# A change to a kernel

A Trainium2 kernel in raw Bass. Each change is traced through the code before it is run; then its result is given, and at the end why.

## The inputs

The reference program's inputs, by name, type and shape:

~~~text
x: float32 [8, 256, 128]
ctx_1024: float32 [8, 256, 128]
mask_Bx1xSxS2_ik1: int32 [8, 1, 256, 256]
L0_attn_w_qkv: float32 [384, 128]
L0_attn_w_out: float32 [128, 128]
L0_attn_fc_code: float32 [1, 16, 2, 8]
L0_xattn_igate_kernel: float32 [384, 4]
L0_xattn_igate_bias: float32 [4]
L0_xattn_fgate_kernel: float32 [384, 4]
L0_xattn_fgate_bias: float32 [4]
L0_xattn_rms_scale: float32 [32]
L0_ffn_W_fc: float32 [512, 128]
L0_ffn_ln_w: float32 [512]
L0_ffn_ln_b: float32 [512]
L0_ffn_W_proj: float32 [128, 512]
L1_attn_norm_w: float32 [128]
L1_attn_norm_b: float32 [128]
L1_attn_in_w: float32 [256, 128]
L1_attn_in_b: float32 [256]
L1_attn_conv_w: float32 [128, 1, 3]
L1_attn_conv_b: float32 [128]
L1_attn_dt_w: float32 [64, 128]
L1_attn_dt_b: float32 [64]
L1_attn_b_w: float32 [64, 128]
L1_attn_b_b: float32 [64]
L1_attn_c_w: float32 [64, 128]
L1_attn_c_b: float32 [64]
L1_attn_a_log: float32 [64]
L1_attn_d: float32 [128]
L1_attn_out_w: float32 [128, 192]
L1_attn_out_b: float32 [128]
L1_xattn_Wk: float32 [128, 128]
L1_xattn_bk: float32 [128]
L1_xattn_Wq: float32 [128, 128]
L1_xattn_bq: float32 [128]
L1_xattn_Wv: float32 [128, 128]
L1_xattn_bv: float32 [128]
L1_xattn_W1: float32 [128, 512]
L1_xattn_b1: float32 [512]
L1_xattn_W2: float32 [512, 128]
L1_xattn_b2: float32 [128]
L1_ffn_W_in: float32 [21840, 128]
L1_ffn_b_in: float32 [21840]
L1_ffn_W_out: float32 [128, 21840]
L2_attn_Wq: float32 [128, 128]
L2_attn_Wk: float32 [128, 128]
L2_attn_Wv: float32 [128, 128]
L2_attn_Wo: float32 [128, 128]
L2_xattn_Wv: float32 [8, 8]
L2_xattn_Wk: float32 [8, 8]
L2_xattn_Wq: float32 [8, 8]
L2_xattn_Wo: float32 [128, 128]
L2_xattn_bo: float32 [128]
L2_ffn_router_w: float32 [128, 8]
L2_ffn_router_b: float32 [8]
L2_ffn_sw1: float32 [128, 256]
L2_ffn_sb1: float32 [256]
L2_ffn_sw2: float32 [256, 128]
L2_ffn_sb2: float32 [128]
L2_ffn_rw1: float32 [8, 128, 256]
L2_ffn_rb1: float32 [8, 256]
L2_ffn_rw2: float32 [8, 256, 128]
L2_ffn_rb2: float32 [8, 128]
L3_attn_W_dq: float32 [32, 128]
L3_attn_W_uq: float32 [128, 32]
L3_attn_W_dkv: float32 [32, 128]
L3_attn_W_uk: float32 [128, 32]
L3_attn_W_uv: float32 [128, 32]
L3_attn_W_o: float32 [128, 128]
L3_xattn_Wq1: float32 [128, 128]
L3_xattn_Wk1: float32 [128, 128]
L3_xattn_Wv1: float32 [128, 128]
L3_xattn_Wq2: float32 [128, 128]
L3_xattn_Wk2: float32 [128, 128]
L3_xattn_Wv2: float32 [128, 128]
L3_xattn_fc1_w: float32 [128, 128]
L3_xattn_fc1_b: float32 [128]
L3_xattn_fc2_w: float32 [128, 128]
L3_xattn_fc2_b: float32 [128]
L3_xattn_ln1_g: float32 [128]
L3_xattn_ln1_b: float32 [128]
L3_xattn_ln2_g: float32 [128]
L3_xattn_ln2_b: float32 [128]
L3_xattn_ln3_g: float32 [128]
L3_xattn_ln3_b: float32 [128]
L3_ffn_w_ln1: float32 [128]
L3_ffn_Wq: float32 [128, 1024]
L3_ffn_Wkva: float32 [128, 48]
L3_ffn_Wkvb: float32 [16, 512]
L3_ffn_Wo: float32 [1024, 128]
L3_ffn_w_ln2: float32 [128]
L3_ffn_Wgate: float32 [128, 8]
L3_ffn_expert_bias: float32 [8]
L3_ffn_Wg: float32 [8, 128, 64]
L3_ffn_Wu: float32 [8, 128, 64]
L3_ffn_Wd: float32 [8, 64, 128]
L3_ffn_sWg: float32 [1, 128, 64]
L3_ffn_sWu: float32 [1, 128, 64]
L3_ffn_sWd: float32 [1, 64, 128]
~~~

## The kernel

This version passes the check below. Parts that the changes do not touch are left out, as marked.

~~~python
from contextlib import ExitStack
import numpy as np
import concourse.bass as bass
from concourse import mybir
F32 = mybir.dt.float32
BF16 = mybir.dt.bfloat16
I32 = mybir.dt.int32
U32 = mybir.dt.uint32
ALU = mybir.AluOpType
ACT = mybir.ActivationFunctionType
AX = mybir.AxisListType
P = 128
B = 8
T = 256
D = 128
NT = B * T // P
TILES = 4
COLS = TILES * P
TURNS = NT // TILES
SEQS = TILES * P // T
HALVES = T // P
LN_EPS = 1e-5
class Chain:
    def __init__(self, eng, sem, turn=0, per_turn=0):
        self.eng, self.sem, self.base, self.per_turn, self.n = eng, sem, turn * per_turn, per_turn, 0
    def __call__(self, step):
        self.n += 1
        step.then_inc(self.sem, 1)
        self.eng.wait_ge(self.sem, self.base + self.n)
    def end(self):
        assert self.n == self.per_turn, f"{self.sem} counts {self.n} steps in a turn"
# ... lines 32 to 35 left out
def measure_tokens(nc, g, name, load_next):
    with ExitStack() as ctx:
        used = g.semaphores
        g.semaphores = []
        sem = lambda n: g.semaphore(nc, ctx, name + "_" + n)
# ... lines 41 to 63 left out
        last = v.tensor_scalar(dst[:, j, :], tiles_of(g.x, t, j), g.moments[:, n, 0:1].rearrange("p n o -> p (n o)"),
                               g.rstd[:, n], ALU.subtract, ALU.mult)
# ... lines 66 to 68 left out
        last = v.bn_stats(g.x_stats[:, bass.ds(t * TILES + j, 1), :].rearrange("p n s -> p (n s)"), tiles_of(g.x, t, j))
    return last
def layer0_attention(nc, g, w):
    HEAD, CODES = 8, 2
    SCALE = HEAD ** -0.5
    with ExitStack() as ctx:
        sb = lambda n, s, d=F32: ctx.enter_context(nc.sbuf_tensor("a0_" + n, s, d))
        ps = lambda n, s, d=F32: ctx.enter_context(nc.psum_tensor("a0_" + n, s, d))
        sem = lambda n: g.semaphore(nc, ctx, "a0_" + n)
# ... lines 78 to 95 left out
        ps_o = ps("ps_o", [P, TILES, D])
        steps, mixed, w_made, w_ready = sem("steps"), sem("mixed"), sem("w_made"), sem("w_ready")
        xn_ready, xT_made, xnT_ready = sem("xn_ready"), sem("xT_made"), sem("xnT_ready")
        qkv_made, q0_ready, max_ready = sem("qkv_made"), sem("q0_ready"), sem("max_ready")
# ... lines 100 to 189 left out
def layer0_mlstm(nc, g, w):
    NH, HD = 4, 32
    V1 = HD + 1
    WIDE = T + P
    with ExitStack() as ctx:
        sb = lambda n, s, d=F32: ctx.enter_context(nc.sbuf_tensor("x0_" + n, s, d))
        ps = lambda n, s, d=F32: ctx.enter_context(nc.psum_tensor("x0_" + n, s, d))
        sem = lambda n: g.semaphore(nc, ctx, "x0_" + n)
# ... lines 198 to 214 left out
        ps_o = ps("ps_o", [P, 512])
        out_of = ps_o[:, 0:HALVES * NH * V1].rearrange("p (j h d) -> p j h d", j=HALVES, h=NH)
        cols_ps = ps_t[:, 0:TILES * 2 * NH].rearrange("p (j k h) -> p j k h", j=TILES, k=2)
        steps, v_ready = sem("steps"), sem("v_ready")
# ... lines 219 to 350 left out
        def _(a):
            a.wait_ge(g.loaded["L0_xattn"], 16)
            with a.Fori(0, TURNS) as t:
# ... lines 354 to 366 left out
                for s in range(SEQS):
                    a.wait_ge(masked, t * SEQS + s + 1)
                    for h in range(NH):
                        for half, part in enumerate((slice(0, T), slice(T, WIDE))):
                            last = a.activation(decay[:, h, part], decay[:, h, part], ACT.Exp,
                                                bias=cols[:, s * HALVES + half, 0, h:h + 1])
# ... lines 373 to 376 left out
def layer0_ternary_ffn(nc, g, w):
    HID = 512
    CHUNKS = HID // P
    with ExitStack() as ctx:
        sb = lambda n, s, d=F32: ctx.enter_context(nc.sbuf_tensor("f0_" + n, s, d))
        ps = lambda n, s, d=F32: ctx.enter_context(nc.psum_tensor("f0_" + n, s, d))
        sem = lambda n: g.semaphore(nc, ctx, "f0_" + n)
# ... lines 384 to 392 left out
        ps_o = ps("ps_o", [P, TILES, D])
        prep, totals_made, w_ready = sem("prep"), sem("totals_made"), sem("w_ready")
# ... lines 395 to 399 left out
        steps = sem("steps")
# ... lines 401 to 477 left out
        def _(a):
# ... lines 479 to 486 left out
            with a.Fori(0, TURNS) as t:
                a.wait_ge(out_made, t)
                for c in range(CHUNKS):
                    a.wait_ge(hT_made, t * CHUNKS + c + 1)
                    a.activation(hT[:, c, :], ps_h[:, c, :], ACT.Identity, scale=w["ln_w"][:, c:c + 1],
                                 bias=w["ln_b"][:, c:c + 1]).then_inc(hT_ready, 1)
def layer1_state_space(nc, g, w):
    S = 64
    PAD = T + 2
    with ExitStack() as ctx:
        sb = lambda n, s, d=F32: ctx.enter_context(nc.sbuf_tensor("a1_" + n, s, d))
        ps = lambda n, s, d=F32: ctx.enter_context(nc.psum_tensor("a1_" + n, s, d))
        sem = lambda n: g.semaphore(nc, ctx, "a1_" + n)
# ... lines 500 to 508 left out
        ps_o = ps("ps_o", [P, TILES, D])
        prep, steps, rate_exp, act_steps = sem("prep"), sem("steps"), sem("rate_exp"), sem("act_steps")
        moments_ready, root_ready, x_ready, w_ready = sem("moments_ready"), sem("root_ready"), sem("x_ready"), sem("w_ready")
# ... lines 512 to 603 left out
        def _(a):
# ... lines 605 to 610 left out
            with a.Fori(0, TURNS) as t:
# ... lines 612 to 617 left out
                a.activation(proj[:, :, 1:T + 1], ps_x[:, :].rearrange("p (s t) -> p s t", s=SEQS), ACT.Identity,
                             bias=w["in_b"][:, 0:1]).then_inc(proj_ready, 1)
# ... lines 620 to 634 left out
def attention16(nc, g, w, name, tag, scale, from_x, causal, values_from_x=False, tail=None):
    NH, HD = 16, 8
# ... lines 637 to 642 left out
    WIDE = T + P if causal else 2 * T
    PAIRS = NH // 2
# ... lines 645 to 648 left out
    with ExitStack() as ctx:
        sb = lambda n, s, d=F32: ctx.enter_context(nc.sbuf_tensor(tag + n, s, d))
        ps = lambda n, s, d=F32: ctx.enter_context(nc.psum_tensor(tag + n, s, d))
        sem = lambda n: g.semaphore(nc, ctx, tag + n)
# ... lines 653 to 656 left out
        queries, keys = sb("queries", [P, PAIRS, COLS], BF16), sb("keys", [P, PAIRS, COLS], BF16)
        zeros, ones16 = sb("zeros", [P, T], BF16), sb("ones16", [P, T], BF16)
        values = sb("values", [P, TILES, D])
        v_ones = sb("v_ones", [P, TILES, NH, V1])
        minus_max = sb("minus_max", [P, SEQS, HALVES, NH])
# ... lines 662 to 665 left out
        mixed = sb("mixed", [P, TILES, NH, HD])
# ... lines 667 to 675 left out
        ps_s = ps("ps_s", [P, 4, 512])
        ps_o = ps("ps_o", [P, 512])
        ps_y = ps("ps_y", [P, TILES, D])
        out_of = ps_o[:, 0:HALVES * NH * V1].rearrange("p (j h d) -> p j h d", j=HALVES, h=NH)
# ... lines 680 to 684 left out
        mixT_made, mixT_ready, y_made, added, steps = (
# ... lines 686 to 747 left out
        def _(v):
# ... lines 749 to 786 left out
            def turn(t, more):
# ... lines 788 to 791 left out
                def shift_rows(s):
                    v.wait_ge(max_made, t * SEQS + s + 1)
                    v.wait_ge(rows_ready[s], t * ROW_DMAS * 16)
                    rows = ps_t[0:NH, cols(s)]
# ... lines 796 to 843 left out
        def _(pe):
# ... lines 845 to 873 left out
            def turn(t, more):
# ... lines 875 to 877 left out
                def score_pair(s, p):
# ... lines 879 to 881 left out
                    at = s * T
# ... lines 883 to 1034 left out
def layer3_latent_attention(nc, g, w):
    with ExitStack() as ctx:
        sb = lambda n, s, d=F32: ctx.enter_context(nc.sbuf_tensor("a3_" + n, s, d))
        sem = lambda n: g.semaphore(nc, ctx, "a3_" + n)
        wide, narrow, values = sb("wide", [P, P]), sb("narrow", [32, P]), sb("v_eff", [32, P])
        w_q, w_k, w_v = sb("w_q", [P, P]), sb("w_k", [P, P]), sb("w_v", [P, P])
# ... lines 1041 to 1070 left out
def layer2_attention(nc, g, w):
    SCALE = D ** -0.5
    WIDE = T + P
    with ExitStack() as ctx:
        sb = lambda n, s, d=F32: ctx.enter_context(nc.sbuf_tensor("a2_" + n, s, d))
        ps = lambda n, s, d=F32: ctx.enter_context(nc.psum_tensor("a2_" + n, s, d))
        sem = lambda n: g.semaphore(nc, ctx, "a2_" + n)
# ... lines 1078 to 1080 left out
        minus_max, sums, inverse = sb("minus_max", [P, TILES]), sb("sums", [P, TILES]), sb("inverse", [P, TILES])
        probs, probsT = sb("probs", [P, TILES, T]), sb("probsT", [P, SEQS, WIDE])
        ps_t, ps_qk, ps_v = ps("ps_t", [P, COLS]), ps("ps_qk", [P, 2, COLS]), ps("ps_v", [P, TILES, D])
        ps_s, ps_pT = ps("ps_s", [P, TILES, T]), ps("ps_pT", [P, SEQS, 512])
        (w_made, w_ready, xn_ready, xT_made, xnT_ready, qkv_made, qk_ready, v_ready, scored, max_ready, exped,
         pT_made, pT_ready, y_made, added, steps) = (
            sem(n) for n in ("w_made", "w_ready", "xn_ready", "xT_made", "xnT_ready", "qkv_made", "qk_ready", "v_ready",
                             "scored", "max_ready", "exped", "pT_made", "pT_ready", "y_made", "added", "steps"))
        block = ctx.enter_context(nc.Block())
        @block.vector
        def _(v):
            v.wait_ge(g.loaded["L2_attn"], 16)
            v.tensor_copy(ident16[:, :], g.ident)
            v.tensor_copy(mask16[:, :], w["mask"])
            v.wait_ge(w_made, 1)
            v.tensor_copy(w_vo[:, :], ps_t[:, 0:D]).then_inc(w_ready, 1)
            with v.Fori(0, TURNS) as t:
# ... lines 1098 to 1101 left out
                v.tensor_copy(values[:, :, :], ps_v[:, :, :]).then_inc(v_ready, 1)
                v.wait_ge(scored, t + 1)
# ... lines 1104 to 1107 left out
                v.tensor_scalar(minus_max[:, :], minus_max[:, :], -SCALE, None, ALU.mult).then_inc(max_ready, 1)
                v.wait_ge(exped, t + 1)
# ... lines 1110 to 1119 left out
        def _(pe):
            pe.wait_ge(g.loaded["L2_attn"], 16)
            pe.matmul(ps_t[:, 0:D], w["wvT"], w["wo"], start=True, stop=True).then_inc(w_made, 1)
            pe.wait_ge(w_ready, 1)
            with pe.Fori(0, TURNS) as t:
# ... lines 1125 to 1143 left out
                last.then_inc(scored, 1)
                pe.wait_ge(exped, t + 1)
# ... lines 1146 to 1148 left out
                last.then_inc(pT_made, 1)
                pe.wait_ge(pT_ready, t + 1)
                pe.wait_ge(v_ready, t + 1)
# ... lines 1152 to 1158 left out
        def _(a):
            with a.Fori(0, TURNS) as t:
                a.wait_ge(xT_made, t + 1)
                a.wait_ge(qkv_made, t)
                a.activation(xnT[:, :], ps_t[:, :], ACT.Copy).then_inc(xnT_ready, 1)
                a.wait_ge(qkv_made, t + 1)
                a.activation(qk[:, :, :], ps_qk[:, :, :], ACT.Copy).then_inc(qk_ready, 1)
                a.wait_ge(max_ready, t + 1)
                for j in range(TILES):
                    n = (j % HALVES + 1) * P
                    last = a.activation(probs[:, j, 0:n], ps_s[:, j, 0:n], ACT.Exp, scale=SCALE,
                                        bias=minus_max[:, j:j + 1], accum_out=sums[:, j:j + 1])
                last.then_inc(exped, 1)
                a.wait_ge(pT_made, t + 1)
                a.activation(probsT[:, :, :], ps_pT[:, :, 0:WIDE], ACT.Copy).then_inc(pT_ready, 1)
# ... lines 1174 to 1177 left out
        last = v.max(top[:, j, :], probs[:, j, 0:E])
# ... lines 1179 to 1182 left out
        last = v.match_replace(rest[:, j, :], top[:, j, :], probs[:, j, :], -2.0)
# ... lines 1184 to 1186 left out
TOP_TWO_STEPS = 5
def layer2_experts(nc, g, w):
    E, CH = 8, 2
    ITEMS = E + 1
    CHUNKS = ITEMS * CH
    with ExitStack() as ctx:
        sb = lambda n, s, d=F32: ctx.enter_context(nc.sbuf_tensor("f2_" + n, s, d))
        ps = lambda n, s, d=F32: ctx.enter_context(nc.psum_tensor("f2_" + n, s, d))
        sem = lambda n: g.semaphore(nc, ctx, "f2_" + n)
# ... lines 1196 to 1202 left out
        ps_h, ps_y = ps("ps_h", [P, 2, COLS]), ps("ps_y", [P, 2, TILES, D])
        (xn_ready, xT_made, xnT_ready, routed, shifted, exped, chosen_ready, chosenT_made, chosenT_ready,
         up_made, gelu_ready, down_made, added, steps, padded) = (
            sem(n) for n in ("xn_ready", "xT_made", "xnT_ready", "routed", "shifted", "exped", "chosen_ready",
# ... lines 1207 to 1210 left out
        def _(v):
            v.memset(probs[:, :, E:E + 6], -1.0).then_inc(padded, 1)
            v.wait_ge(padded, 1)
            with v.Fori(0, TURNS) as t:
# ... lines 1215 to 1220 left out
                v.wait_ge(exped, t + 1)
# ... lines 1222 to 1285 left out
        def _(a):
            a.wait_ge(g.loaded["L2_ffn"], 16)
            with a.Fori(0, TURNS) as t:
                a.wait_ge(xT_made, t + 1)
                a.wait_ge(up_made, t * CHUNKS)
                a.activation(xnT[:, :], ps_t[:, :], ACT.Copy).then_inc(xnT_ready, 1)
                a.wait_ge(shifted, t + 1)
                a.activation(probs[:, :, 0:E], probs[:, :, 0:E], ACT.Exp).then_inc(exped, 1)
                for i in range(CHUNKS):
                    a.wait_ge(up_made, t * CHUNKS + i + 1)
                    a.wait_ge(down_made, t * ITEMS + max(i // CH - 1, 0))
                    a.activation(hT[:, i % 4, :], ps_h[:, i % 2, :], ACT.Gelu, bias=w["b1"][:, i:i + 1]).then_inc(gelu_ready, 1)
                    if i == 12:
                        a.wait_ge(chosenT_made, t + 1)
                        a.activation(chosenT[:, :], ps_t[0:E, :], ACT.Copy).then_inc(chosenT_ready, 1)
def layer3_block(nc, g, w):
# ... lines 1302 to 1304 left out
    with ExitStack() as ctx:
        sb = lambda n, s, d=F32: ctx.enter_context(nc.sbuf_tensor("x3_" + n, s, d))
        ps = lambda n, s, d=F32: ctx.enter_context(nc.psum_tensor("x3_" + n, s, d))
        sem = lambda n: g.semaphore(nc, ctx, "x3_" + n)
# ... lines 1309 to 1313 left out
        mask = sb("mask", [P, SEQS, HALVES, T])
        scores, probsT = sb("scores", [P, TILES, T]), sb("probsT", [P, SEQS, 512])
        minus_max, sums, inverse = sb("minus_max", [P, TILES]), sb("sums", [P, TILES]), sb("inverse", [P, TILES])
# ... lines 1317 to 1319 left out
        ps_s, ps_pT = ps("ps_s", [P, TILES, T]), ps("ps_pT", [P, SEQS, 512])
        (tokens_ready, tT_made, tT_ready, src_ready, qkv_made, qk_ready, v_ready, scored, counted, count_made,
         max_ready, exped, pT_made, pT_ready, z_made, var_ready, rstd_ready, h_made, h_ready, y_made, added,
         steps, pool_steps, const_ready) = (
            sem(n) for n in ("tokens_ready", "tT_made", "tT_ready", "src_ready", "qkv_made", "qk_ready", "v_ready",
# ... lines 1325 to 1343 left out
        def _(v):
            v.wait_ge(g.loaded["L3_xattn"], 16)
            def attend(t, step, which):
                v.wait_ge(qkv_made, t * 2 + which + 1)
                v.tensor_copy(values[:, :, :], ps_v[:, :, :]).then_inc(v_ready, 1)
                v.wait_ge(scored, t * 2 + which + 1)
                first = ps_s[0:1, :, :].rearrange("p (s j) k -> p s j k", s=SEQS)[:, :, 0, :]
                step(v.tensor_scalar(nonzero[:, :, :], first, 0.0, None, ALU.not_equal))
                v.tensor_reduce(count[:, :], nonzero[:, :, :], AX.X, ALU.add).then_inc(counted, 1)
                v.wait_ge(count_made, t * 2 + which + 1)
# ... lines 1354 to 1365 left out
                v.tensor_scalar(minus_max[:, :], minus_max[:, :], -SCALE, None, ALU.mult).then_inc(max_ready, 1)
                v.wait_ge(exped, t * 2 + which + 1)
                step(v.reciprocal(inverse[:, :], sums[:, :]))
                v.wait_ge(z_made, t * 2 + which + 1)
# ... lines 1370 to 1389 left out
            with v.Fori(0, TURNS) as t:
# ... lines 1391 to 1393 left out
                for which in (SELF, CROSS):
                    attend(t, step, which)
                    layer_norm(t, step, which).then_inc(tokens_ready, 1)
                    v.wait_ge(tokens_ready, t * 3 + which + 2)
# ... lines 1398 to 1407 left out
        def _(pe):
            pe.wait_ge(g.loaded["L3_xattn"], 16)
            def transpose(t, k):
                pe.wait_ge(tokens_ready, t * 3 + k + 1)
                for j in range(TILES):
                    last = pe.transpose(ps_t[:, j * P:(j + 1) * P], tokens[:, j, :], g.ident)
                last.then_inc(tT_made, 1)
                pe.wait_ge(tT_ready, t * 3 + k + 1)
            def attend(t, which):
# ... lines 1417 to 1424 left out
                pe.wait_ge(qk_ready, t * 2 + which + 1)
# ... lines 1426 to 1428 left out
                last.then_inc(scored, 1)
                pe.wait_ge(counted, t * 2 + which + 1)
                pe.matmul(ps_t[:, 0:SEQS], g.ones[0:1, 0:P], count[:, :], start=True, stop=True).then_inc(count_made, 1)
                pe.wait_ge(exped, t * 2 + which + 1)
# ... lines 1433 to 1437 left out
                last.then_inc(pT_made, 1)
                pe.wait_ge(pT_ready, t * 2 + which + 1)
                pe.wait_ge(v_ready, t * 2 + which + 1)
# ... lines 1441 to 1459 left out
        def _(a):
            with a.Fori(0, TURNS) as t:
                for k in range(3):
                    a.wait_ge(tT_made, t * 3 + k + 1)
                    a.activation(tokensT[:, :], ps_t[:, :], ACT.Copy).then_inc(tT_ready, 1)
# ... lines 1465 to 1467 left out
                    a.activation(qk[:, :, :], ps_qk[:, :, :], ACT.Copy).then_inc(qk_ready, 1)
                    a.wait_ge(max_ready, t * 2 + k + 1)
                    for j in range(TILES):
                        last = a.activation(scores[:, j, :], scores[:, j, :], ACT.Exp, scale=SCALE,
                                            bias=minus_max[:, j:j + 1], accum_out=sums[:, j:j + 1])
                    last.then_inc(exped, 1)
                    a.wait_ge(pT_made, t * 2 + k + 1)
                    pT = ps_pT[:, :, :].rearrange("p s (h k) -> p s h k", h=HALVES)
                    to = probsT[:, :, :].rearrange("p s (h k) -> p s h k", h=HALVES)
                    if k == SELF:
                        a.activation(to[:, :, 0, :], pT[:, :, 0, :], ACT.Copy)
                        a.activation(to[:, :, 1, P:T], pT[:, :, 1, P:T], ACT.Copy).then_inc(pT_ready, 1)
                    else:
                        a.activation(probsT[:, :, :], ps_pT[:, :, :], ACT.Copy).then_inc(pT_ready, 1)
TREES, FAN, DEPTH = 4, 4, 5
# ... lines 1483 to 1485 left out
WIDTHS = [TREES * FAN ** (d + 1) for d in range(DENSE)]
ROW = 2 * FAN * D + FAN
def layer1_trees(nc, g, w):
# ... lines 1489 to 1493 left out
    ITEMS = LOW * TILES
    FOLDED = TREES * FAN // 2
    with ExitStack() as ctx:
        sb = lambda n, s, d=F32: ctx.enter_context(nc.sbuf_tensor("f1_" + n, s, d))
        ps = lambda n, s, d=F32: ctx.enter_context(nc.psum_tensor("f1_" + n, s, d))
        sem = lambda n: g.semaphore(nc, ctx, "f1_" + n)
# ... lines 1500 to 1507 left out
        rows = sb("rows", [P, TILES, TREES, ROW])
        product = sb("product", [P, 2, TREES * FAN, D])
        ps_t, ps_in, ps_o = ps("ps_t", [P, COLS]), ps("ps_in", [P, 3, 512]), ps("ps_o", [P, TILES, 512])
# ... lines 1511 to 1520 left out
        ps_flat = ps_in[:, :, :].rearrange("p b n -> p (b n)")
# ... lines 1522 to 1538 left out
        def _(v):
# ... lines 1540 to 1553 left out
            with v.Fori(0, TURNS) as t:
# ... lines 1555 to 1557 left out
                for j in range(TILES):
# ... lines 1559 to 1561 left out
                    for d in range(DENSE):
                        at = slice(level_at[d], level_at[d] + WIDTHS[d])
# ... lines 1564 to 1609 left out
                def use(n):
# ... lines 1611 to 1616 left out
                    v.tensor_tensor(product[:, n % 2, :, :].rearrange("p (r f) d -> p r f d", f=FAN),
                                    rows[:, j, :, FAN * D:2 * FAN * D].rearrange("p r (f d) -> p r f d", f=FAN),
                                    low_act[:, q, :].rearrange("p r (f o) -> p r f o", o=1)
                                    .broadcast_to([P, TREES, FAN, D]), ALU.mult).then_inc(rows_used, 1)
# ... lines 1621 to 1623 left out
                point(0, slice(0, Q)).then_inc(index_ready, TILES)
# ... lines 1625 to 1630 left out
                v.tensor_tensor(tiles_of(g.x, t), tiles_of(g.x, t), ps_o[:, :, 0:D], ALU.add).then_inc(added, 1)
# ... lines 1632 to 1635 left out
        def _(pe):
            pe.wait_ge(g.loaded["L1_ffn"], 16)
            with pe.Fori(0, TURNS) as t:
# ... lines 1639 to 1662 left out
                for n in range(ITEMS):
                    pe.wait_ge(product_ready, t * ITEMS + n + 1)
                    for k in range(FOLDED):
                        last = pe.matmul(ps_o[:, n % TILES, 0:D], g.ident, product[:, n % 2, k, :], start=False,
# ... lines 1667 to 1669 left out
        def _(a):
            with a.Fori(0, TURNS) as t:
                a.wait_ge(xT_made, t + 1)
                a.activation(xnT[:, :], ps_t[:, :], ACT.Copy).then_inc(xnT_ready, 1)
                for j in range(TILES):
                    a.wait_ge(biased, t * TILES + j + 1)
                    for d in range(DENSE):
                        part = act[d][:, j * TREES:(j + 1) * TREES, :, :].rearrange("p q c f -> p (q c f)")
                        last = a.activation(part, part, ACT.Gelu)
                    last.then_inc(act_ready, 1)
                for j in range(TILES):
                    a.wait_ge(mT_made, t * TILES + j + 1)
                    full = CHUNKS[3] + CHUNKS[2]
                    a.activation(maskedT[:, 0:full, :].rearrange("p c n -> p (c n)"), ps_flat[:, 0:full * P], ACT.Copy)
                    for i in range(full, ALL):
                        k = chunks[i][1]
                        last = a.activation(maskedT[0:k, i, :], ps_flat[0:k, i * P:(i + 1) * P], ACT.Copy)
                    last.then_inc(mT_ready, 1)
                for n in range(ITEMS):
                    part = low_act[:, n % TILES * TREES:(n % TILES + 1) * TREES, :]
# ... lines 1690 to 1696 stand in the diff
    E, HIDDEN = 8, 64
    EXPERTS = E + 1
    GROUPS = (EXPERTS + 1) // 2
    RING = 3
    with ExitStack() as ctx:
        sb = lambda n, s, d=F32: ctx.enter_context(nc.sbuf_tensor("f3_" + n, s, d))
        ps = lambda n, s, d=F32: ctx.enter_context(nc.psum_tensor("f3_" + n, s, d))
        sem = lambda n: g.semaphore(nc, ctx, "f3_" + n)
        ident16, mask16 = sb("ident16", [P, P], BF16), sb("mask16", [P, P], BF16)
        tokens, scaled, featuresT = sb("tokens", [P, TILES, D]), sb("scaled", [P, TILES, D]), sb("featuresT", [P, COLS])
        stats, moments = sb("stats", [P, TILES, 6]), sb("moments", [P, TILES, 2])
# ... lines 1708 to 1717 stand in the diff
        top, chosen = sb("top", [P, TILES, 8]), sb("chosen", [P, TILES, E])
# ... lines 1719 to 1733 stand in the diff
            sem(n) for n in ("mixed_ready", "mT_made", "mT_ready", "y_made", "routed", "shifted", "odds_ready", "gu_made",
                             "silu_ready", "h_ready", "down_made", "summed", "added", "steps", "pool_steps"))
# ... lines 1736 to 1746 stand in the diff
            pool.wait_ge(g.loaded["L3_ffn"], 16)
            pool.memset(exponent[:, :], -0.5).then_inc(const_ready, 1)
            pool.wait_ge(const_ready, 1)
            with pool.Fori(0, TURNS) as t:
                step = Chain(pool, pool_steps, t, ROT + 2)
                def root_mean_square(k):
                    pool.wait_ge(power_ready, t * 2 + k + 1)
# ... lines 1754 to 1763 stand in the diff
        @block.vector
        def _(v):
            v.wait_ge(g.loaded["L3_ffn"], 16)
            v.tensor_copy(ident16[:, :], g.ident)
# ... lines 1768 to 1773 stand in the diff
                step(last)
                v.memset(scratch[:, k:k + 1], 0.0)
                for j in range(TILES):
                    last = v.bn_aggr(moments[:, j, :], stats[:, j, :])
# ... lines 1778 to 1780 left out
                v.wait_ge(rms_ready, t * 2 + k + 1)
                for j in range(TILES):
                    last = v.tensor_scalar(scaled[:, j, :], tokens[:, j, :], rms[:, j:j + 1], None, ALU.mult)
                last.then_inc(scaled_ready, 1)
# ... lines 1785 to 1820 stand in the diff
                v.wait_ge(routed, t + 1)
                step(v.tensor_reduce(peak[:, :], ps_router, AX.X, ALU.max))
                v.tensor_tensor(odds[:, :, 0:E], ps_router, per_token(peak), ALU.subtract).then_inc(shifted, 1)
                v.wait_ge(odds_ready, t + 1)
                step(v.tensor_reduce(total[:, :], odds[:, :, 0:E], AX.X, ALU.add))
                step(v.reciprocal(total[:, :], total[:, :]))
                step(v.tensor_tensor(odds[:, :, 0:E], odds[:, :, 0:E], per_token(total), ALU.mult))
                top_two(v, step, scratch, odds, top, rest, chosen)
                step(v.tensor_reduce(peak[:, :], chosen[:, :, :], AX.X, ALU.add))
                step(v.reciprocal(peak[:, :], peak[:, :]))
                v.tensor_tensor(chosen[:, :, :], chosen[:, :, :], per_token(peak), ALU.mult)
                for q in range(GROUPS + 1):
                    if q < GROUPS:
                        rows = HIDDEN * len(experts_of[q])
                        v.wait_ge(silu_ready, t * GROUPS + q + 1)
                        v.tensor_tensor(hidden[0:rows, q, :], gate[0:rows, q % 2, :], pair_banks[q % 2][0:rows, 1, :], ALU.mult)\
# ... lines 1837 to 1848 left out
                v.tensor_tensor(tiles_of(g.x, t), tiles_of(g.x, t), tokens[:, :, :], ALU.add).then_inc(added, 1)
                v.wait_ge(added, t + 1)
                step.end()
        @block.tensor
# ... lines 1853 to 1858 stand in the diff
                    for j in range(TILES):
                        last = pe.transpose(ps_t[:, j * P:(j + 1) * P], scaled[:, j, :], g.ident)
                    last.then_inc(xT_made, 1)
# ... lines 1862 to 1892 stand in the diff
                    pe.matmul(out[:, T:WIDE], ident16[:, :], mask16[:, :], start=False, stop=True).then_inc(scored, 1)
                def turn_probs(n):
                    pe.wait_ge(exped, t * ITEMS + n + 1)
                    if n >= 2:
                        pe.wait_ge(pT_ready, t * ITEMS + n - 1)
                    for at in (0, P, T):
# ... lines 1899 to 1926 stand in the diff
                            pe.wait_ge(mT_ready, t * TILES + j - RING + 1)
                        for c in range(4):
                            last = pe.transpose(ps_s[:, j % RING, c * P:(c + 1) * P], mixed[:, j, c * P:(c + 1) * P], g.ident)
                        last.then_inc(mT_made, 1)
                    if j > 0:
                        pe.wait_ge(mT_ready, t * TILES + j)
                        for c in range(4):
                            last = pe.matmul(ps_y[:, j - 1, :], mixedT[:, j - 1, c, :], w["o"][:, c * P:(c + 1) * P],
# ... lines 1935 to 1937 left out
                for j in range(TILES):
                    pe.matmul(ps_router[:, j, :], featuresT[:, j * P:(j + 1) * P], w["router"], start=True, stop=False)
                    last = pe.matmul(ps_router[:, j, :], g.ones[0:1, 0:P], w["router_b"], start=False, stop=True)
                last.then_inc(routed, 1)
                for q in range(GROUPS + 1):
                    if q < GROUPS:
                        if q >= 2:
                            pe.wait_ge(h_ready, t * GROUPS + q - 1)
                        rows = HIDDEN * len(experts_of[q])
                        for i, m in enumerate(("gate", "up")):
                            last = pe.matmul(pair_banks[q % 2][0:rows, i, :], w[m][:, q * P:q * P + rows], featuresT[:, :],
                                             start=True, stop=True)
                        last.then_inc(gu_made, 1)
                    for e in experts_of[q - 1] if q else ():
# ... lines 1952 to 1954 left out
                        rows = slice(HIDDEN * (e % 2), HIDDEN * (e % 2) + HIDDEN)
                        for j in range(TILES):
                            last = pe.matmul(down_banks[e % 2][:, j, :], hidden[rows, e // 2, j * P:(j + 1) * P],
                                             w["down"][rows, e // 2 * P:(e // 2 + 1) * P], start=True, stop=True)
                        last.then_inc(down_made, 1)
# ... lines 1960 to 1979 stand in the diff
                    a.activation(mixedT[:, j, :, :].rearrange("p c n -> p (c n)"), ps_s[:, j % RING, :], ACT.Copy).then_inc(mT_ready, 1)
                a.wait_ge(shifted, t + 1)
                a.activation(odds[:, :, 0:E], odds[:, :, 0:E], ACT.Exp).then_inc(odds_ready, 1)
                for q in range(GROUPS):
                    rows = HIDDEN * len(experts_of[q])
# ... lines 1985 to 1987 left out
                    a.activation(gate[0:rows, q % 2, :], pair_banks[q % 2][0:rows, 0, :], ACT.Silu).then_inc(silu_ready, 1)
# ... lines 1989 to 1995 left out
def layouts(a):
    f = np.float32
    col = lambda x: np.asarray(x).reshape(-1, P).T
    row = lambda x: np.broadcast_to(np.asarray(x).reshape(1, -1), (P, np.asarray(x).size))
# ... lines 2000 to 2030 left out
    one = lambda name: a[name].reshape(-1, 1)
# ... lines 2032 to 2045 left out
    hide = lambda seen: np.where(seen, 0, -1e30).astype(f)
# ... lines 2047 to 2063 left out
    causal = k_i <= q_i
# ... lines 2065 to 2084 left out
    out["L3_xattn"] = {
# ... lines 2086 to 2089 left out
        "key_index": row(key_index.astype(f)), "causal": late.reshape(P, 2 * T),
    }
    w_in = a["L1_ffn_W_in"].reshape(TREES, NODES, FAN, D)
    w_out = a["L1_ffn_W_out"].T.reshape(TREES, NODES, FAN, D)
    b_in = a["L1_ffn_b_in"].reshape(TREES, NODES, FAN)
    level = lambda m, d: m[:, ABOVE[d]:ABOVE[d] + FAN ** d].reshape(WIDTHS[d], -1)
    outs = []
    for d in (3, 2, 1, 0):
        m = level(w_out, d)
        for c in range(0, len(m), P):
            part = np.zeros((P, D), f)
            part[:len(m[c:c + P])] = m[c:c + P]
            outs.append(part)
    order = (3, 0, 1, 2)
    first_row = np.concatenate([np.tile(np.arange(TREES) * NODES + ABOVE[d], TILES) for d in range(DENSE, DEPTH + 1)])
    out["L1_ffn"] = {
        "in": np.concatenate([level(w_in, d).T for d in order], axis=1),
        "bias": row(np.concatenate([level(b_in, d).T for d in order], axis=1)),
        "out": np.concatenate(outs, axis=1), "ranks": row(np.tile(np.arange(FAN, 0, -1).astype(f), TILES * TREES)),
        "first_row": row(first_row.astype(f)),
# ... lines 2110 to 2120 stand in the diff
    cos[32:] = np.repeat(np.cos(angle), 2, axis=0)
    sin[32:] = np.repeat(np.sin(angle), 2, axis=0) * np.tile([[-1], [1]], (rope // 2, 1))
    pairs = lambda m: np.concatenate(list(m), axis=1)
    L3f = lambda n: a["L3_ffn_" + n]
# ... lines 2125 to 2132 stand in the diff
        "down": downs3.reshape(5, P, P).transpose(1, 0, 2).reshape(P, 5 * P),
    }
    return out
def packed(parts):
    where, cols, at = {}, [], 0
    for name, p in parts.items():
        p = np.asarray(p)
        full = np.zeros((P, p.shape[1]), p.dtype)
        full[:p.shape[0]] = p
        where[name] = (p.shape[0], at, p.shape[1])
        cols.append(full)
        at += p.shape[1]
    return np.ascontiguousarray(np.concatenate(cols, axis=1)), where
def arrays_of(inputs, names):
    a = {k: np.asarray(v) for k, v in inputs.items()}
    arrays, where = {}, {}
    for name, parts in layouts(a).items():
        if name == "shared" or name in names:
            arrays["w_" + name], where[name] = packed(parts)
    ctx = a["ctx_1024"].reshape(NT, P, D)
    arrays["ctx"] = np.ascontiguousarray(ctx)
    arrays["ctxT"] = np.ascontiguousarray(ctx.reshape(NT * P, D).T)
# ... lines 2155 to 2157 left out
    mask = a["mask_Bx1xSxS2_ik1"].reshape(B, T, T)
# ... lines 2159 to 2181 left out
        tiles, g.loaded, weights = {}, {}, {}
# ... lines 2183 to 2238 left out
~~~

## The check

Each version is built for the chip and then run in the instruction-level simulator with its race detector on. The run must end, and the outputs must be finite and agree with the reference within bounds. A version can fail by a data race, a semaphore race, a deadlock, NaN or inf, wrong values, a read of memory that it has not written, or a refusal by the build. The simulator fills memory that was never written with NaN and refuses most reads of bytes that still belong to an earlier tile.

## Change 1, to the kernel above

~~~diff
--- before.py
+++ after.py
@@ -1690,7 +1690,7 @@
                     a.wait_ge(dots_ready, t * ITEMS + n + 1)
                     a.activation(part, part, ACT.Gelu).then_inc(low_ready, 1)
 def layer3_rotary_experts(nc, g, w):
-    NH, PLAIN, HD = 16, 32, 64
+    NH, PLAIN, HD, LATENTS = 16, 32, 64, 16
     PAIRS = NH // 2
     WIDE = T + P
     ITEMS = SEQS * NH
@@ -1708,10 +1708,10 @@
         power, rms, exponent = sb("power", [P, TILES]), sb("rms", [P, TILES]), sb("exponent", [P, TILES])
         scratch = sb("scratch", [P, 2])
         swapped = sb("swapped", [P, 2, COLS])
-        latents = sb("latents", [HD, COLS])
-        queries, keys = sb("queries", [P, PAIRS, COLS]), sb("keys", [P, PAIRS, COLS])
+        latents = sb("latents", [P, COLS])
+        queries, w_q = sb("queries", [P, PAIRS, COLS]), sb("w_q", [P, NH, HD])
         values = sb("values", [P, TILES, NH * PLAIN])
-        minus_max, sums = sb("minus_max", [P, SEQS, HALVES, NH]), sb("sums", [P, SEQS, HALVES, NH])
+        minus_max, sums = sb("minus_max", [P, TILES, NH]), sb("sums", [P, TILES, NH])
         probs, probsT = sb("probs", [P, RING, WIDE]), sb("probsT", [P, 2, WIDE])
         mixed, mixedT = sb("mixed", [P, TILES, NH * PLAIN]), sb("mixedT", [P, TILES, 4, P])
         peak, total = sb("peak", [P, TILES]), sb("total", [P, TILES])
@@ -1719,15 +1719,18 @@
         odds, rest = sb("odds", [P, TILES, E + 6]), sb("rest", [P, TILES, E + 6])
         gate, hidden = sb("gate", [P, 2, COLS]), sb("hidden", [P, GROUPS, COLS])
         ps_s, ps_pT = ps("ps_s", [P, RING, 512]), ps("ps_pT", [P, 2, 512])
-        ps_o, ps_y = ps("ps_o", [P, HALVES, 512]), ps("ps_y", [P, TILES, D])
+        ps_o, ps_y = ps("ps_o", [P, 2, 512]), ps("ps_y", [P, TILES, D])
         ps_t = ps_s[:, 2, :]
+        ps_flat = ps_y[:, :, :].rearrange("p j d -> p (j d)")
+        items = [(n // 4, n // 2 % 2, n % 2) for n in range(ITEMS)]
+        out_of = lambda p: ps_o[:, p % 2, 0:TILES * 2 * PLAIN].rearrange("p (j i d) -> p j i d", j=TILES, i=2)
         ps_router = ps_o[:, 0, 0:TILES * E].rearrange("p (j e) -> p j e", j=TILES)
         pair_banks = (ps_s[:, 0:2, :], ps_pT[:, :, :])
         down_banks = (ps_y[:, :, :], ps_t.rearrange("p (j d) -> p j d", j=TILES))
         (const_ready, padded, power_ready, rms_ready, scaled_ready, xT_made, features_ready, projected, turned,
-         rotated, k_made, k_ready, v_made, v_ready, scored, max_ready, exped, pT_made, pT_ready, pv_made) = (
+         rotated, w_made, w_ready, v_made, v_ready, scored, max_ready, exped, pT_made, pT_ready, pv_made) = (
             sem(n) for n in ("const_ready", "padded", "power_ready", "rms_ready", "scaled_ready", "xT_made",
-                             "features_ready", "projected", "turned", "rotated", "k_made", "k_ready", "v_made", "v_ready",
+                             "features_ready", "projected", "turned", "rotated", "w_made", "w_ready", "v_made", "v_ready",
                              "scored", "max_ready", "exped", "pT_made", "pT_ready", "pv_made"))
         (mixed_ready, mT_made, mT_ready, y_made, routed, shifted, odds_ready, gu_made, silu_ready, h_ready,
          down_made, summed, added, steps, pool_steps) = (
@@ -1736,11 +1739,11 @@
         block = ctx.enter_context(nc.Block())
         per_token = lambda a: a[:, :].rearrange("p (j o) -> p j o", o=1).broadcast_to([P, TILES, E])
         by_seq = lambda a: a.rearrange("p (s t) -> p s t", s=SEQS)
-        table = lambda m, rows: w[m][0:rows, :].rearrange("p (o t) -> p o t", o=1).broadcast_to([rows, SEQS, T])
+        table = lambda m: w[m].rearrange("p (o t) -> p o t", o=1).broadcast_to([P, SEQS, T])
         SWAP = [i ^ 1 for i in range(32)]
-        turns_of = [("_k", HD, latents[:, :], ps_pT[0:HD, 0, :])] +\
-            [("_q", P, queries[:, p, :], ps_s[:, p % 2, :]) for p in range(PAIRS)]
+        turns_of = [("_k", latents[:, :], ps_pT[:, 0, :])] + [("_q", queries[:, p, :], ps_flat) for p in range(PAIRS)]
         ROT = len(turns_of)
+        AHEAD = 2
         experts_of = [[e for e in (2 * q, 2 * q + 1) if e < EXPERTS] for q in range(GROUPS)]
         @block.gpsimd
         def _(pool):
@@ -1754,10 +1757,10 @@
                     step(pool.tensor_tensor(rms[:, :], power[:, :], g.eps.broadcast_to([P, TILES]), ALU.add))
                     pool.tensor_tensor(rms[:, :], rms[:, :], exponent[:, :], ALU.pow).then_inc(rms_ready, 1)
                 root_mean_square(0)
-                for k, (which, rows, dst, _) in enumerate(turns_of):
+                for k, (which, dst, _) in enumerate(turns_of):
                     pool.wait_ge(turned, t * ROT + k + 1)
-                    part = swapped[0:rows, k % 2, :]
-                    step(pool.tensor_tensor(by_seq(part), by_seq(part), table("sin" + which, rows), ALU.mult))
+                    part = swapped[:, k % 2, :]
+                    step(pool.tensor_tensor(by_seq(part), by_seq(part), table("sin" + which), ALU.mult))
                     pool.tensor_tensor(dst, dst, part, ALU.add).then_inc(rotated, 1)
                 root_mean_square(1)
                 step.end()
@@ -1768,6 +1771,10 @@
             v.tensor_copy(mask16[:, :], w["mask"])
             v.memset(odds[:, :, E:E + 6], -1.0).then_inc(padded, 1)
             v.wait_ge(padded, 1)
+            v.memset(w_q[:, :, LATENTS:PLAIN], 0.0)
+            v.tensor_copy(w_q[:, :, PLAIN:HD], w["q"].rearrange("p (h d) -> p h d", h=NH)[:, :, PLAIN:HD])
+            v.wait_ge(w_made, 4)
+            v.tensor_copy(w_q[:, :, 0:LATENTS], ps_o[:, 0, 0:NH * LATENTS].rearrange("p (h r) -> p h r", h=NH)).then_inc(w_ready, 1)
             def scale_tokens(t, step, k, weight):
                 for j in range(TILES):
                     last = v.bn_stats(stats[:, j, :], tokens[:, j, :])
@@ -1785,36 +1792,41 @@
                 v.wait_ge(xT_made, t * 2 + k + 1)
                 v.tensor_scalar(featuresT[:, :], ps_t, w[weight], None, ALU.mult).then_inc(features_ready, 1)
             with v.Fori(0, TURNS) as t:
-                step = Chain(v, steps, t, 2 * 3 + SEQS + TOP_TWO_STEPS + 8)
+                step = Chain(v, steps, t, 2 * 3 + PAIRS + TOP_TWO_STEPS + 8)
                 step(normalise(v, g, t, tokens))
                 scale_tokens(t, step, 0, "ln1")
-                for k, (which, rows, dst, src) in enumerate(turns_of):
+                def rotate(k):
+                    which, dst, src = turns_of[k]
                     v.wait_ge(projected, t * ROT + k + 1)
                     v.wait_ge(rotated, t * ROT + max(k - 1, 0))
-                    v.tensor_tensor(by_seq(dst), by_seq(src), table("cos" + which, rows), ALU.mult)
-                    v.stream_shuffle(swapped[0:rows, k % 2, :], src, SWAP).then_inc(turned, 1)
+                    v.tensor_tensor(by_seq(dst), by_seq(src), table("cos" + which), ALU.mult)
+                    v.stream_shuffle(swapped[:, k % 2, :], src, SWAP).then_inc(turned, 1)
+                def normalise_pair(p):
+                    v.wait_ge(pv_made, t * ITEMS + 4 * (p + 1))
+                    of_pair = sums[:, :, 2 * p:2 * p + 2]
+                    step(v.reciprocal(of_pair, of_pair))
+                    v.tensor_tensor(mixed[:, :, 2 * p * PLAIN:(2 * p + 2) * PLAIN].rearrange("p j (i d) -> p j i d", i=2), out_of(p),
+                                    of_pair.rearrange("p j (i o) -> p j i o", o=1).broadcast_to([P, TILES, 2, PLAIN]), ALU.mult)\
+                        .then_inc(mixed_ready, 1)
+                for k in range(AHEAD + 1):
+                    rotate(k)
                 for i in range(ITEMS + 3):
-                    s, h = divmod(i, NH)
                     if i < ITEMS:
+                        p, s, of_pair = items[i]
+                        h, j = 2 * p + of_pair, s * HALVES
                         v.wait_ge(scored, t * ITEMS + i + 1)
-                        v.tensor_reduce(minus_max[:, s, 0, h:h + 1], ps_s[:, i % RING, 0:P], AX.X, ALU.max, negate=True)
-                        v.tensor_reduce(minus_max[:, s, 1, h:h + 1], ps_s[:, i % RING, P:WIDE], AX.X, ALU.max, negate=True)\
+                        v.tensor_reduce(minus_max[:, j, h:h + 1], ps_s[:, i % RING, 0:P], AX.X, ALU.max, negate=True)
+                        v.tensor_reduce(minus_max[:, j + 1, h:h + 1], ps_s[:, i % RING, P:WIDE], AX.X, ALU.max, negate=True)\
                             .then_inc(max_ready, 1)
                     if 2 <= i < ITEMS + 2:
                         n = i - 2
                         v.wait_ge(pT_made, t * ITEMS + n + 1)
                         v.wait_ge(pv_made, t * ITEMS + max(n - 1, 0))
                         v.tensor_copy(probsT[:, n % 2, :], ps_pT[:, n % 2, 0:WIDE]).then_inc(pT_ready, 1)
-                    if i >= 3 and (i - 3) % NH == NH - 1:
-                        s = (i - 3) // NH
-                        v.wait_ge(pv_made, t * ITEMS + (s + 1) * NH)
-                        step(v.reciprocal(sums[:, s, :, :], sums[:, s, :, :]))
-                        for half in range(HALVES):
-                            last = v.tensor_tensor(mixed[:, s * HALVES + half, :].rearrange("p (h d) -> p h d", h=NH),
-                                                   ps_o[:, half, :].rearrange("p (h d) -> p h d", h=NH),
-                                                   sums[:, s, half, :].rearrange("p (h o) -> p h o", o=1)
-                                                   .broadcast_to([P, NH, PLAIN]), ALU.mult)
-                        last.then_inc(mixed_ready, 1)
+                    if i % 4 == 2 and i // 4 + AHEAD < PAIRS:
+                        rotate(1 + i // 4 + AHEAD)
+                    if i >= 6 and i % 4 == 2:
+                        normalise_pair(i // 4 - 1)
                 v.wait_ge(y_made, t + 1)
                 step(v.tensor_tensor(tokens[:, :, :], tokens[:, :, :], ps_y[:, :, :], ALU.add))
                 scale_tokens(t, step, 1, "ln2")
@@ -1853,6 +1865,15 @@
         def _(pe):
             pe.wait_ge(g.loaded["L3_ffn"], 16)
             pe.wait_ge(padded, 1)
+            for j in range(4):
+                rows = slice(PLAIN * j, PLAIN * (j + 1))
+                for c in range(NH // 4):
+                    h = 4 * c + j
+                    last = pe.matmul(ps_o[:, 0, h * LATENTS:(h + 1) * LATENTS], w["q_plainT"][rows, c * P:(c + 1) * P],
+                                     w["kvbT"][rows, c * LATENTS:(c + 1) * LATENTS], start=True, stop=True)
+                last.then_inc(w_made, 1)
+                pe.wait_ge(w_made, j + 1)
+            pe.wait_ge(w_ready, 1)
             with pe.Fori(0, TURNS) as t:
                 def transpose_tokens(k):
                     pe.wait_ge(scaled_ready, t * 2 + k + 1)
@@ -1862,31 +1883,28 @@
                     pe.wait_ge(features_ready, t * 2 + k + 1)
                 pe.wait_ge(summed, t * EXPERTS)
                 transpose_tokens(0)
-                pe.matmul(ps_pT[0:HD, 0, :], w["kva"], featuresT[:, :], start=True, stop=True).then_inc(projected, 1)
-                for p in range(PAIRS):
-                    if p >= 2:
-                        pe.wait_ge(turned, t * ROT + p)
-                    pe.matmul(ps_s[:, p % 2, :], w["q"][:, p * P:(p + 1) * P], featuresT[:, :], start=True, stop=True)\
-                        .then_inc(projected, 1)
+                pe.matmul(ps_pT[:, 0, :], w["kva"], featuresT[:, :], start=True, stop=True).then_inc(projected, 1)
+                def project_pair(p):
+                    if p > 0:
+                        pe.wait_ge(turned, t * ROT + p + 1)
+                    pe.matmul(ps_flat, w_q[:, 2 * p:2 * p + 2, :].rearrange("p h d -> p (h d)"), featuresT[:, :],
+                              start=True, stop=True).then_inc(projected, 1)
+                for p in range(AHEAD):
+                    project_pair(p)
                 pe.wait_ge(rotated, t * ROT + 1)
-                for p in range(PAIRS):
-                    if p >= 2:
-                        pe.wait_ge(k_ready, t * PAIRS + p - 1)
-                    pe.matmul(ps_pT[:, p % 2, :], w["kvb_wide"][:, p * P:(p + 1) * P], latents[:, :], start=True, stop=True)\
-                        .then_inc(k_made, 1)
                 for j in range(TILES):
                     if j >= 2:
                         pe.wait_ge(v_ready, t * TILES + j - 1)
-                    pe.matmul(ps_o[:, j % 2, :], latents[0:w["kvb"].shape[0], j * P:(j + 1) * P], w["kvb"], start=True, stop=True)\
+                    pe.matmul(ps_o[:, j % 2, :], latents[0:LATENTS, j * P:(j + 1) * P], w["kvb"], start=True, stop=True)\
                         .then_inc(v_made, 1)
                 def score(i):
-                    s, h = divmod(i, NH)
+                    p, s, of_pair = items[i]
                     if i >= RING:
                         pe.wait_ge(exped, t * ITEMS + i - RING + 1)
-                    rows = slice(HD * (h % 2), HD * (h % 2) + HD)
+                    rows = slice(HD * of_pair, HD * (of_pair + 1))
                     out, at = ps_s[:, i % RING, :], s * T
-                    q = lambda half: queries[rows, h // 2, at + half * P:at + (half + 1) * P]
-                    k = lambda n: keys[rows, h // 2, at:at + n]
+                    q = lambda half: queries[rows, p, at + half * P:at + (half + 1) * P]
+                    k = lambda n: latents[rows, at:at + n]
                     pe.matmul(out[:, 0:P], q(0), k(P), start=True, stop=False)
                     pe.matmul(out[:, 0:P], ident16[:, :], mask16[:, :], start=False, stop=True)
                     pe.matmul(out[:, P:WIDE], q(1), k(T), start=True, stop=False)
@@ -1899,28 +1917,31 @@
                         last = pe.transpose(ps_pT[:, n % 2, at:at + P], probs[:, n % RING, at:at + P], g.ident)
                     last.then_inc(pT_made, 1)
                 def weigh(n):
-                    s, h = divmod(n, NH)
+                    p, s, of_pair = items[n]
+                    h = 2 * p + of_pair
                     pe.wait_ge(pT_ready, t * ITEMS + n + 1)
-                    if h == 0 and s > 0:
-                        pe.wait_ge(mixed_ready, t * SEQS + s)
+                    if n % 4 == 0 and p >= 2:
+                        pe.wait_ge(mixed_ready, t * PAIRS + p - 1)
                     val = lambda half: values[:, s * HALVES + half, h * PLAIN:(h + 1) * PLAIN]
-                    out = lambda half: ps_o[:, half, h * PLAIN:(h + 1) * PLAIN]
+                    out = lambda half: out_of(p)[:, s * HALVES + half, of_pair, :]
                     pr = lambda at: probsT[:, n % 2, at:at + P]
                     pe.matmul(out(0), pr(0), val(0), start=True, stop=True)
                     pe.matmul(out(1), pr(P), val(0), start=True, stop=False)
                     pe.matmul(out(1), pr(T), val(1), start=False, stop=True).then_inc(pv_made, 1)
-                pe.wait_ge(k_ready, (t + 1) * PAIRS)
-                pe.wait_ge(rotated, (t + 1) * ROT)
                 for i in range(ITEMS + 3):
                     if i < ITEMS:
+                        if i % 4 == 0:
+                            pe.wait_ge(rotated, t * ROT + i // 4 + 2)
                         score(i)
+                        if i % 4 == 1 and i // 4 + AHEAD < PAIRS:
+                            project_pair(i // 4 + AHEAD)
                     if 2 <= i < ITEMS + 2:
                         turn_probs(i - 2)
                     if i == 3:
                         pe.wait_ge(v_ready, (t + 1) * TILES)
                     if i >= 3:
                         weigh(i - 3)
-                pe.wait_ge(mixed_ready, (t + 1) * SEQS)
+                pe.wait_ge(mixed_ready, (t + 1) * PAIRS)
                 for j in range(TILES + 1):
                     if j < TILES:
                         if j >= RING:
@@ -1960,20 +1981,19 @@
         @block.scalar
         def _(a):
             with a.Fori(0, TURNS) as t:
-                for p in range(PAIRS):
-                    a.wait_ge(k_made, t * PAIRS + p + 1)
-                    a.activation(keys[:, p, :], ps_pT[:, p % 2, :], ACT.Copy).then_inc(k_ready, 1)
                 for j in range(TILES):
                     a.wait_ge(v_made, t * TILES + j + 1)
                     a.activation(values[:, j, :], ps_o[:, j % 2, :], ACT.Copy).then_inc(v_ready, 1)
                 for i in range(ITEMS):
-                    s, h = divmod(i, NH)
+                    p, s, of_pair = items[i]
+                    h = 2 * p + of_pair
                     a.wait_ge(max_ready, t * ITEMS + i + 1)
                     if i >= RING:
                         a.wait_ge(pT_made, t * ITEMS + i - RING + 1)
                     for half, (at, n) in enumerate(((0, P), (P, T))):
                         last = a.activation(probs[:, i % RING, at:at + n], ps_s[:, i % RING, at:at + n], ACT.Exp,
-                                            bias=minus_max[:, s, half, h:h + 1], accum_out=sums[:, s, half, h:h + 1])
+                                            bias=minus_max[:, s * HALVES + half, h:h + 1],
+                                            accum_out=sums[:, s * HALVES + half, h:h + 1])
                     last.then_inc(exped, 1)
                 for j in range(TILES):
                     a.wait_ge(mT_made, t * TILES + j + 1)
@@ -2110,11 +2130,10 @@
     }
     kva, kvb = a["L3_ffn_Wkva"], a["L3_ffn_Wkvb"]
     latent, rope = kvb.shape[0], 32
-    kva_wide = np.zeros((P, 64), f)
-    kva_wide[:, 0:latent], kva_wide[:, 32:64] = kva[:, 0:latent], kva[:, latent:]
-    kvb_wide = np.zeros((64, 16, 64), f)
-    kvb_wide[0:latent, :, 0:32] = kvb.reshape(latent, 16, 32)
-    kvb_wide[32:64, :, 32:64] = np.eye(rope, dtype=f)[:, None, :]
+    kva_wide = np.zeros((P, 2, 64), f)
+    kva_wide[:, :, 0:latent], kva_wide[:, :, 32:64] = kva[:, None, 0:latent], kva[:, None, latent:]
+    q_plainT = a["L3_ffn_Wq"].reshape(P, 4, 4, 64)[..., 0:32].transpose(2, 3, 1, 0)
+    kvbT = kvb.reshape(latent, 4, 4, 32).transpose(2, 3, 1, 0)
     freqs = (1.0 / np.float32(100000.0) ** (np.arange(0, rope, 2, dtype=f) / rope)).astype(f)
     angle = np.outer(np.arange(T, dtype=f), freqs).astype(f).T
     cos, sin = np.ones((64, T), f), np.zeros((64, T), f)
@@ -2125,8 +2144,10 @@
     downs3 = np.zeros((5, 2, 64, P), f)
     downs3.reshape(10, 64, P)[0:9] = list(L3f("Wd")) + list(L3f("sWd"))
     out["L3_ffn"] = {
-        "q": L3f("Wq"), "kva": kva_wide, "kvb": kvb, "kvb_wide": kvb_wide.reshape(64, 16 * 64),
-        "cos_k": cos, "sin_k": sin, "cos_q": np.tile(cos, (2, 1)) / 8, "sin_q": np.tile(sin, (2, 1)) / 8, "mask": hide(causal),
+        "q": L3f("Wq"), "kva": kva_wide.reshape(P, P), "kvb": kvb,
+        "q_plainT": q_plainT.reshape(P, 4 * P), "kvbT": kvbT.reshape(P, 4 * latent),
+        "cos_k": np.tile(cos, (2, 1)), "sin_k": np.tile(sin, (2, 1)),
+        "cos_q": np.tile(cos, (2, 1)) / 8, "sin_q": np.tile(sin, (2, 1)) / 8, "mask": hide(causal),
         "o": L3f("Wo").reshape(16, 64, P)[:, 0:32].reshape(4, P, P).transpose(1, 0, 2).reshape(P, 512),
         "ln1": one("L3_ffn_w_ln1"), "ln2": one("L3_ffn_w_ln2"), "router": L3f("Wgate"), "router_b": line("L3_ffn_expert_bias"),
         "gate": pairs(list(L3f("Wg")) + list(L3f("sWg"))), "up": pairs(list(L3f("Wu")) + list(L3f("sWu"))),
~~~

### Trace

1. Hunks in order.
 - `LATENTS` = 16 is added.
 - `latents` becomes [P, COLS], `keys` goes, and `w_q` [P, 16, 64] comes. `minus_max` and `sums` become [P, TILES, NH].
 - `ps_flat` is the `ps_y` bank as [P, 512]. `items` orders work by pair, sequence, head of pair. `out_of(p)` is bank p%2 of `ps_o`. `k_made`/`k_ready` become `w_made`/`w_ready`.
 - `table` and `turns_of` use 128 rows, and AHEAD = 2.
 - Pool uses full-height `swapped`.
 - Vector gets a `w_q` preamble, `rotate` inside the item loop and `normalise_pair`. The Chain count uses PAIRS.
 - PE gets 16 preamble matmuls, `project_pair` spread over the loop, and scores against `latents`.
 - Scalar loses the key copies and is re-indexed.
 - Host layouts: doubled `kva`, `q_plainT`, `kvbT`, tiled `cos_k`/`sin_k`.

2. Host algebra. `q_plainT` is (P, c, j, d) transposed to (j, d, c, P): row 32j+d, column cP+feature, for head 4c+j. `kvbT` has row 32j+d, column 16c+r. The matmul with `h = 4 * c + j` gives out[feature, r] = sum over d of Wq[feature,h,d]·kvb[r,h,d]. That is the old plain key product moved onto the query. Scaling: `cos_q` is 1/8 on plain rows and `cos_k` is 1, so the score is the same. Columns 16:32 of `w_q` are zeroed and the matching `kva` columns are zero too. Rope columns come from `w["q"]`. The second copy in `kva_wide` puts the same latents at rows 64..127, needed by `k = lambda n: latents[rows, at:at + n]` when of_pair is 1. For `kvb`'s row count, 16 is consistent with every shape here.

3. Preamble order. Vector increments `padded`, issues the memset and rope copy, then waits `w_made` 4. PE waits `padded` 1, so no cycle. PE increments `w_made` once per j and waits j+1. Can different row tiles meet in `ps_o` bank 0? The Trainium skill's PSUM page says two TensorE writes from different row tiles into one bank × quadrant collide. Here rows 0, 32, 64, 96 are different tiles, and `pe.wait_ge(w_made, j + 1)` closes each group before the next. Row 96 is a listed start. Each matmul is a lone start=True over its own 16 columns, so cleared bits lose nothing.

4. Are all `w_q` bytes there before use? Three Vector writes cover 16:32, 32:64 and 0:16; the last increments `w_ready`, and Vector is strict FIFO per the skill. PE passes `pe.wait_ge(w_ready, 1)` before `project_pair`. The same wait guards bank 0 of `ps_o` against the value matmuls.

5. PSUM space: `ps_s` 3, `ps_pT` 2, `ps_o` 2, `ps_y` 1, total 8 banks as before. SBUF loses 16 KiB of `keys` and gains 4 KiB of `w_q` and a small weight change that is net negative.

6. Rotations. Vector does k = 0, 1, 2 first, then at i = 2, 6, ..., 22 does `rotate(1 + i // 4 + AHEAD)` = 3..8: nine in all, equal to ROT. PE projects kva, pairs 0 and 1, then pairs 2..7 at i = 1, 5, ..., 21: also nine `projected`.
 `project_pair(p)` waits `turned` 9t+p+1, which counts k = 0..p, so pair p-1 has been read by both the multiply and the shuffle. Bank `ps_flat` is never overwritten early.
 Pair 0 has no wait; its bank's last readers are the previous turn's, closed by `pe.wait_ge(summed, t * EXPERTS)`.
 `swapped[:, k % 2]`: k waits `rotated` 9t+k-1, which covers k-2. For k = 0, 9t covers the previous k = 8.

7. Could the interleaving deadlock? First trips: PE i=0 waits `rotated` 9t+2 (k = 0, 1), done from Vector's prologue. PE i=1 projects pair 2 after `turned` 9t+3, also from the prologue. Vector i=2 rotates k=3, needing `projected` 9t+4 from PE i=1. PE i=5 projects pair 3, needing `turned` 9t+4 from Vector i=2, which needs only PE up to i=2.
 Middle: PE i=12 needs `rotated` 9t+5, i.e. k=4 from Vector i=6. Last: PE i=28 needs 9t+9, k=8 from Vector i=22, with pair 7 projected at PE i=21. Every edge points back in i.

8. Attention output banks. Weighing p=0 begins at PE i=3 after `v_ready` (t+1)·4, so the value copies have left `ps_o`. For n%4==0 and p>=2, PE waits `mixed_ready` 8t+p-1, i.e. pairs 0..p-2 normalised; bank p%2 was last held by pair p-2. While Vector reads pair p, PE writes pair p+1 in the other bank. `normalise_pair` runs at i = 6, 10, ..., 34 for p = 0..7. At i=6 it waits `pv_made` 32t+4, from weigh(3) at PE i=6, which needs `pT_ready` 4 from Vector i=5. At i=34 it waits 32t+32 from weigh(31) at PE i=34, needing copy 31 done at Vector i=33. PE n=8 at i=11 needs pair 0, done at Vector i=6. No cycle.
 Within an item, out(1) starts then accumulates immediately, with no start=True between.

9. Is `sums` raced? Vector inverts columns 2p:2p+2 across four tiles after `pv_made` 4(p+1), which is behind all four `exped`. Scalar may meanwhile write pair p+1's columns: disjoint bytes, though interleaved with the strided read. An overlap test by bounding range would object, but the accesses share no memory. The `minus_max` indices agree: Vector writes j = 2s and j+1, Scalar reads `s * HALVES + half`.

10. Operand shapes. `sums` broadcast has free strides 16, 1, 0 over [4, 2, 32]: three free dims. `out_of(p)` is contiguous over 256 columns and `mixed` has stride 512 outside runs of 64. The skill names three 3-D patterns for tensor_tensor and treats the partition count as separate, so this fits. Only one input is in PSUM. Pool touches only SBUF.

11. Chain. Vector steps now hold eight reciprocals instead of two, and the constant says PAIRS in place of SEQS. Pool still has nine rotations plus two roots: ROT + 2.

12. Remaining buffers. `ps_pT[:, 0, :]` holds the key projection until k=0 is turned; PE passes `rotated` 9t+1 before turn_probs(0) writes there. `ps_s` banks 0 and 1 no longer carry projections; score(2) in bank 2 follows `features_ready`. `ps_y` is rewritten by the output matmuls only after `mixed_ready` 8(t+1), behind Vector's rotate(8). Removed `k_made`/`k_ready` waits vanish with both sides; the old full `rotated` wait is replaced by one per pair at i%4==0.

13. Weighing. No fault was met. The riskiest new access is the single `ps_flat` bank shared by successive query projections, closed by `pe.wait_ge(turned, t * ROT + p + 1)`; next is the strided in-place reciprocal beside Scalar's accumulations, disjoint by columns. The forecast is that the version passes, the residual doubt lying in overlap granularity and pattern limits.

Verdict before the run: it passes the check (chance of passing: 84 in 100).

### Result

The version passed the check.

## Why change 1 passed

A near version failed with a data race:

~~~text
PsumBankConflict: PSUM bank conflict (core 0): PE WRITE(f3_ps_o) and the earlier PE WRITE(f3_ps_o) both use PSUM bank 5, partitions 0-31, and nothing orders them: the earlier instruction is PE instruction #6833 and engine PE is only synchronized with PE instructions through #6832. PSUM collision: two Tensor Engine matmuls from different row tiles (stationary operands at SBUF partitions 0 and 32, tiling mode 32x128) write the same PSUM bank quadrant (partitions 0-127 and 0-127) without ordering. The PE array runs different row tiles of one tiling mode concurrently; on trn2 this is NRT error 1004 (PSUM_COLLISION) at 4 or more fp32 columns per matmul and silently wrong sums at 1-2 columns.
[cut]
~~~

From that version to this one:

~~~diff
--- before.py
+++ after.py
@@ -1774,5 +1774,5 @@
             v.memset(w_q[:, :, LATENTS:PLAIN], 0.0)
             v.tensor_copy(w_q[:, :, PLAIN:HD], w["q"].rearrange("p (h d) -> p h d", h=NH)[:, :, PLAIN:HD])
-            v.wait_ge(w_made, 1)
+            v.wait_ge(w_made, 4)
             v.tensor_copy(w_q[:, :, 0:LATENTS], ps_o[:, 0, 0:NH * LATENTS].rearrange("p (h r) -> p h r", h=NH)).then_inc(w_ready, 1)
             def scale_tokens(t, step, k, weight):
@@ -1866,9 +1866,12 @@
             pe.wait_ge(g.loaded["L3_ffn"], 16)
             pe.wait_ge(padded, 1)
-            for h in range(NH):
-                rows = slice(PLAIN * (h % 4), PLAIN * (h % 4 + 1))
-                last = pe.matmul(ps_o[:, 0, h * LATENTS:(h + 1) * LATENTS], w["q_plainT"][rows, h // 4 * P:(h // 4 + 1) * P],
-                                 w["kvbT"][rows, h // 4 * LATENTS:(h // 4 + 1) * LATENTS], start=True, stop=True)
-            last.then_inc(w_made, 1)
+            for j in range(4):
+                rows = slice(PLAIN * j, PLAIN * (j + 1))
+                for c in range(NH // 4):
+                    h = 4 * c + j
+                    last = pe.matmul(ps_o[:, 0, h * LATENTS:(h + 1) * LATENTS], w["q_plainT"][rows, c * P:(c + 1) * P],
+                                     w["kvbT"][rows, c * LATENTS:(c + 1) * LATENTS], start=True, stop=True)
+                last.then_inc(w_made, 1)
+                pe.wait_ge(w_made, j + 1)
             pe.wait_ge(w_ready, 1)
             with pe.Fori(0, TURNS) as t:
~~~

The likeliest place to break is the preamble that builds `w_q`. Its sixteen matmuls take their operands from partitions starting at 0, 32, 64 and 96, and all write `ps_o[:, 0, ...]`. Separate columns do not help. The PSUM skill page states that two TensorE writes from different row tiles into one bank × quadrant collide, and that software must order them.

The near version looped over `h` with `rows = slice(PLAIN * (h % 4), PLAIN * (h % 4 + 1))`, changing row tile at every matmul, with one increment after the last. The message reports stationary operands at partitions 0 and 32, bank 5, the earlier write being #6833 while PE was synchronized only through #6832. That pair is likely `h` = 0 and `h` = 1.

The passing version runs the four heads of one row tile together, then `last.then_inc(w_made, 1)` and `pe.wait_ge(w_made, j + 1)`. Within a group the row tile is the same, and matmuls complete in program order by the TensorE page, so the last increment covers the group. Vector's `v.wait_ge(w_made, 4)` keeps its read behind the fourth group, and `pe.wait_ge(w_ready, 1)` keeps the value matmuls off that bank until the copy is done. A chip run of either version is not run.

The trace in hindsight. The forecast was right. Step 3 decided it: it asked whether different row tiles meet in bank 0 of `ps_o` and closed that with `pe.wait_ge(w_made, j + 1)`, the line the near version lacked. Step 13 ranked `ps_flat` as the riskiest access, whereas the near run broke in the preamble of step 3. Step 2 took the row count of `kvb` as 16; the pass agrees with that value. Step 9 left open how the checker compares strided accesses to `sums`, and step 10 relied on pattern limits; the pass settles both for this simulator and build only.

To carry over. When a change packs matmuls of one tiling mode whose operands start at different 32-partition rows into one PSUM bank quadrant, check that a completion wait or an explicit drain separates every change of row tile, even where the output columns are disjoint.
